# Attention softmax denominators: one second-half block is folded into the pre-summed tile by an accumulating GpSimd DMA, with the PE denominator schedule and semaphores adjusted

A Trainium2 kernel in raw Bass, reviewed for correctness before it was run.

## The reference

~~~python
import numpy as np
import jax
import jax.numpy as jnp
def _softmax(x, axis=-1):
    return jax.nn.softmax(x, axis=axis)
def _gelu(x):
    return jax.nn.gelu(x, approximate=True)
def _silu(x):
    return jax.nn.silu(x)
def _sigmoid(x):
    return jax.nn.sigmoid(x)
def _layernorm(x, axis=-1, eps=1e-05):
    m = jnp.mean(x, axis=axis, keepdims=True)
    v = jnp.var(x, axis=axis, keepdims=True)
    return (x - m) / jnp.sqrt(v + eps)
def _scatter_add(tgt, idx, src, axis=0):
    return tgt.at[idx].add(src)
def _segment_sum(src, seg, n):
    return jax.ops.segment_sum(src, seg, n)
kernel_name = 'mk_seq_preln_d1_jaxref_r2_9c740d'
def setup_inputs(seed: int=0):
    np.random.seed(seed)
    _w = jnp.asarray
    def _L0_attn_setup():
        import jax, jax.numpy as jnp
        import numpy as np
        D_MODEL, N_HEADS = (512, 16)
        D_H = D_MODEL // N_HEADS
        D_HR = D_H // 2
        D_LATENT = 128
        THETA = 10000.0
        def rope(x, theta=THETA):
            S, d = (x.shape[-2], x.shape[-1])
            inv = theta ** (-jnp.arange(0, d, 2, dtype=jnp.float32) / d)
            ang = jnp.arange(S, dtype=jnp.float32)[:, None] * inv
            cos, sin = (jnp.cos(ang), jnp.sin(ang))
            x1, x2 = (x[..., 0::2], x[..., 1::2])
            r1 = x1 * cos - x2 * sin
            r2 = x1 * sin + x2 * cos
            return jnp.stack([r1, r2], axis=-1).reshape(x.shape)
        key = jax.random.key(seed)
        ks = jax.random.split(key, 9)
        s = lambda fan_in: 1.0 / np.sqrt(fan_in)
        return {'x': jax.random.normal(ks[0], (4, 1024, D_MODEL), jnp.float32), 'W_DQ': jax.random.normal(ks[1], (D_MODEL, D_LATENT), jnp.float32) * s(D_MODEL), 'W_UQ': jax.random.normal(ks[2], (D_LATENT, N_HEADS * D_H), jnp.float32) * s(D_LATENT), 'W_QR': jax.random.normal(ks[3], (D_LATENT, N_HEADS * D_HR), jnp.float32) * s(D_LATENT), 'W_DKV': jax.random.normal(ks[4], (D_MODEL, D_LATENT), jnp.float32) * s(D_MODEL), 'W_UK': jax.random.normal(ks[5], (D_LATENT, N_HEADS * D_H), jnp.float32) * s(D_LATENT), 'W_UV': jax.random.normal(ks[6], (D_LATENT, N_HEADS * D_H), jnp.float32) * s(D_LATENT), 'W_KR': jax.random.normal(ks[7], (D_MODEL, D_HR), jnp.float32) * s(D_MODEL), 'W_O': jax.random.normal(ks[8], (N_HEADS * D_H, D_MODEL), jnp.float32) * s(N_HEADS * D_H)}
    _L0_attn_in = _L0_attn_setup()
    def _L0_ffn_setup():
        import jax, jax.numpy as jnp
        import numpy as np
        BLOCK = 16
        _GRID = jnp.array([0.0, 0.5, 1.0, 1.5, 2.0, 3.0, 4.0, 6.0], dtype=jnp.float32)
        _MID = jnp.array([0.25, 0.75, 1.25, 1.75, 2.5, 3.5, 5.0], dtype=jnp.float32)
        def fp4_quant_dequant(x):
            shape = x.shape
            xb = x.reshape(shape[:-1] + (shape[-1] // BLOCK, BLOCK))
            scale = jnp.max(jnp.abs(xb), axis=-1, keepdims=True) / 6.0
            scale = jnp.maximum(scale, jnp.float32(1e-12))
            xn = xb / scale
            idx = jnp.searchsorted(_MID, jnp.abs(xn))
            q = _GRID[idx] * jnp.sign(xn) * scale
            return q.reshape(shape)
        def fp4_linear(x, w):
            xq = fp4_quant_dequant(x)
            wq = fp4_quant_dequant(w)
            return jnp.einsum('bsk,nk->bsn', xq, wq)
        key = jax.random.key(seed)
        k1, k2, k3, k4 = jax.random.split(key, 4)
        H, I = (512, 1408)
        x = jax.random.normal(k1, (4, 2048, H), dtype=jnp.float32)
        w_gate = jax.random.normal(k2, (I, H), dtype=jnp.float32) * 0.02
        w_up = jax.random.normal(k3, (I, H), dtype=jnp.float32) * 0.02
        w_down = jax.random.normal(k4, (H, I), dtype=jnp.float32) * 0.02
        return {'x': x, 'w_gate': w_gate, 'w_up': w_up, 'w_down': w_down}
    _L0_ffn_in = _L0_ffn_setup()
    _d = {'L0_attn_x': _L0_attn_in['x'], 'L0_attn_W_DQ': _L0_attn_in['W_DQ'], 'L0_attn_W_UQ': _L0_attn_in['W_UQ'], 'L0_attn_W_QR': _L0_attn_in['W_QR'], 'L0_attn_W_DKV': _L0_attn_in['W_DKV'], 'L0_attn_W_UK': _L0_attn_in['W_UK'], 'L0_attn_W_UV': _L0_attn_in['W_UV'], 'L0_attn_W_KR': _L0_attn_in['W_KR'], 'L0_attn_W_O': _L0_attn_in['W_O'], 'L0_ffn_w_gate': _L0_ffn_in['w_gate'], 'L0_ffn_w_up': _L0_ffn_in['w_up'], 'L0_ffn_w_down': _L0_ffn_in['w_down']}
    _x0 = _d['L0_attn_x']
    _d['L0_attn_x'] = jax.random.normal(jax.random.fold_in(jax.random.key(seed), 1), (8, 1024, 512), dtype=_x0.dtype)
    del _x0
    return _d
def reference(L0_attn_x, L0_attn_W_DQ, L0_attn_W_UQ, L0_attn_W_QR, L0_attn_W_DKV, L0_attn_W_UK, L0_attn_W_UV, L0_attn_W_KR, L0_attn_W_O, L0_ffn_w_gate, L0_ffn_w_up, L0_ffn_w_down):
    def _L0_attn_ref(x, W_DQ, W_UQ, W_QR, W_DKV, W_UK, W_UV, W_KR, W_O):
        import jax, jax.numpy as jnp
        import numpy as np
        D_MODEL, N_HEADS = (512, 16)
        D_H = D_MODEL // N_HEADS
        D_HR = D_H // 2
        D_LATENT = 128
        THETA = 10000.0
        def rope(x, theta=THETA):
            S, d = (x.shape[-2], x.shape[-1])
            inv = theta ** (-jnp.arange(0, d, 2, dtype=jnp.float32) / d)
            ang = jnp.arange(S, dtype=jnp.float32)[:, None] * inv
            cos, sin = (jnp.cos(ang), jnp.sin(ang))
            x1, x2 = (x[..., 0::2], x[..., 1::2])
            r1 = x1 * cos - x2 * sin
            r2 = x1 * sin + x2 * cos
            return jnp.stack([r1, r2], axis=-1).reshape(x.shape)
        B, S, _ = x.shape
        d_qk = D_H + D_HR
        c_q = x @ W_DQ
        Qc = (c_q @ W_UQ).reshape(B, S, N_HEADS, D_H).transpose(0, 2, 1, 3)
        Qr = (c_q @ W_QR).reshape(B, S, N_HEADS, D_HR).transpose(0, 2, 1, 3)
        Qr = rope(Qr)
        c_kv = x @ W_DKV
        Kc = (c_kv @ W_UK).reshape(B, S, N_HEADS, D_H).transpose(0, 2, 1, 3)
        Kr = rope((x @ W_KR)[:, None, :, :])
        Kr = jnp.broadcast_to(Kr, (B, N_HEADS, S, D_HR))
        V = (c_kv @ W_UV).reshape(B, S, N_HEADS, D_H).transpose(0, 2, 1, 3)
        Q = jnp.concatenate([Qc, Qr], axis=-1)
        K = jnp.concatenate([Kc, Kr], axis=-1)
        scores = jnp.einsum('bhqd,bhkd->bhqk', Q, K)
        scores = jnp.clip(scores, -80.0, 80.0)
        causal = jnp.tril(jnp.ones((S, S), dtype=bool))
        scores = jnp.where(causal, scores, -jnp.inf)
        weights = jax.nn.softmax(scores / jnp.sqrt(jnp.float32(d_qk)), axis=-1)
        attn = jnp.einsum('bhqk,bhkd->bhqd', weights, V)
        attn = attn.transpose(0, 2, 1, 3).reshape(B, S, N_HEADS * D_H)
        return attn @ W_O
    def _L0_ffn_ref(x, w_gate, w_up, w_down):
        import jax, jax.numpy as jnp
        import numpy as np
        BLOCK = 16
        _GRID = jnp.array([0.0, 0.5, 1.0, 1.5, 2.0, 3.0, 4.0, 6.0], dtype=jnp.float32)
        _MID = jnp.array([0.25, 0.75, 1.25, 1.75, 2.5, 3.5, 5.0], dtype=jnp.float32)
        def fp4_quant_dequant(x):
            shape = x.shape
            xb = x.reshape(shape[:-1] + (shape[-1] // BLOCK, BLOCK))
            scale = jnp.max(jnp.abs(xb), axis=-1, keepdims=True) / 6.0
            scale = jnp.maximum(scale, jnp.float32(1e-12))
            xn = xb / scale
            idx = jnp.searchsorted(_MID, jnp.abs(xn))
            q = _GRID[idx] * jnp.sign(xn) * scale
            return q.reshape(shape)
        def fp4_linear(x, w):
            xq = fp4_quant_dequant(x)
            wq = fp4_quant_dequant(w)
            return jnp.einsum('bsk,nk->bsn', xq, wq)
        gate = fp4_linear(x, w_gate)
        y = fp4_linear(x, w_up)
        h = jax.nn.silu(gate) * y
        return fp4_linear(h, w_down)
    x = L0_attn_x
    x = x + _L0_attn_ref(_layernorm(x, axis=-1), L0_attn_W_DQ, L0_attn_W_UQ, L0_attn_W_QR, L0_attn_W_DKV, L0_attn_W_UK, L0_attn_W_UV, L0_attn_W_KR, L0_attn_W_O)
    x = x + _L0_ffn_ref(_layernorm(x, axis=-1), L0_ffn_w_gate, L0_ffn_w_up, L0_ffn_w_down)
    return x
_drawn_inputs = setup_inputs
def setup_inputs(seed=0):
    import zlib
    import numpy as np
    out = dict(_drawn_inputs(seed))
    spreads = {}
    factors = {}
    for name, (base, spread) in spreads.items():
        noise = np.random.default_rng([zlib.crc32(name.encode()), seed]).standard_normal(out[name].shape)
        drawn = base * np.exp(spread * noise) if base else spread * noise
        out[name] = jnp.asarray(drawn.astype(out[name].dtype))
    for name, factor in factors.items():
        out[name] = (out[name] * factor).astype(out[name].dtype)
    return out
~~~

## The kernel before

This version passed the check below.

Parts that the change does not touch are left out, as marked.

~~~python
from contextlib import ExitStack
import numpy as np
import concourse.bass as bass
from concourse import mybir
F32 = mybir.dt.float32
F32R = mybir.dt.float32r
I32 = mybir.dt.int32
U8 = mybir.dt.uint8
ALU = mybir.AluOpType
ACT = mybir.ActivationFunctionType
AX_X = mybir.AxisListType.X
P = 128
BANK = 512
S = 1024
D = 512
HEADS, DH, DR = 16, 32, 16
LAT = 128
DC = D // P
NI = 4
GROUPS = HEADS // NI
F = 1408
FC = F // P
QB = 16
LN_EPS = 1e-5
CLIP = 80.0
SCALE = 1.0 / float(np.sqrt(np.float32(DH + DR)))
P_MAX = float(np.exp(CLIP * SCALE))
P_MIN = float(np.exp(-CLIP * SCALE))
def rope_tables():
# ... lines 30 to 33 left out
    turn = np.tile(np.concatenate([-sin, sin]), (P // DR, 1))
    planes = [np.tile(-sin, (reps, 1)), np.tile(cos, (reps, 1)), np.tile(sin, (reps, 1)), turn]
# ... lines 36 to 38 left out
MAGIC = float(2 ** 22)
TIES = float(1.0 - 2.0 ** -23)
MIN_SCALE = float(np.float32(1e-12))
SIXTH = float(np.float32(1.0) / np.float32(6.0))
EXPONENT, TOP_MANTISSA = 0x7F800000, 0x00400000
SCALES_STEPS, ROUND_STEPS = 4, 3
# ... lines 45 to 56 left out
CODE_ZERO = 64.0
CODE_STEP = float(2 ** 23)
CODES = 4
CONSTANT_BYTES = float(np.frombuffer(bytes([64] * CODES), np.float32)[0])
# ... lines 61 to 68 left out
def fp4_round(dve, y, big, tmp, sem, base):
    bits = big.bitcast(I32)
    dve.tensor_scalar(bits, bits, EXPONENT, TOP_MANTISSA, ALU.bitwise_and, ALU.bitwise_or).then_inc(sem, 1)
    own(dve, sem, base + 1)
    dve.scalar_tensor_tensor(out=tmp, in0=big, scalar=1.5, in1=y, op0=ALU.max, op1=ALU.add).then_inc(sem, 1)
    own(dve, sem, base + 2)
    dve.scalar_tensor_tensor(out=y, in0=big, scalar=1.5, in1=tmp, op0=ALU.max, op1=ALU.subtract,
# ... lines 76 to 80 left out
FREED_BY_ACT = ["K0", "K1", "Q0", "Q1", "V0", "V1"]
FREED_BY_DVE = ["C0", "C1", "KR", "X0", "X1", "R"]
STORES1 = 14 * 16
class Front:
    def __init__(self, nc, ctx, t):
        def sb(name, shape, dt=F32):
            return ctx.enter_context(nc.sbuf_tensor("sb_" + name, shape, dt, side="right"))
        def sem(name):
            return ctx.enter_context(nc.semaphore(name))
# ... lines 90 to 95 left out
        WP = t["w_all"].shape[-1]
# ... lines 97 to 133 left out
def projections(nc, t, B, front):
    with ExitStack() as ctx:
        def sb(name, shape, dt=F32):
            return ctx.enter_context(nc.sbuf_tensor("sb_" + name, shape, dt))
        def sem(name):
            return ctx.enter_context(nc.semaphore(name))
        O_LAT, O_KR, O_UQ, O_UK, O_UV, O_QR = 0, 1024, 1536, 2048, 2560, 3072
        NW = O_QR + 256
        ring = [ctx.enter_context(nc.psum_tensor(f"p1_ring{i}", [P, 2, BANK], F32)) for i in range(RING1)]
# ... lines 143 to 167 left out
        WP = t["w_all"].shape[-1]
# ... lines 169 to 294 left out
        def _(pool):
# ... lines 296 to 312 left out
            def body(n, b, half, last):
                for k, name in enumerate(("KR", "R")):
# ... lines 315 to 320 left out
                    (freed_last if last else freed)(pool, n, name)
                    pool.tensor_tensor(a, a, b_, ALU.add).then_inc(rope_sum, 1)
                    pool.wait_ge(rope_hi, n * 2 + k + 1)
                    pool.tensor_tensor(lo, a, hi, ALU.subtract).then_inc(rope_lo, 1)
# ... lines 325 to 385 left out
        def _(dve):
# ... lines 387 to 390 left out
            def row_stats(m):
# ... lines 392 to 402 left out
                dve.tensor_scalar(negmean[:], moments[:, :, 0], -1.0, None, ALU.mult).then_inc(s_stat, 1)
                dve.tensor_scalar(vareps[:], moments[:, :, 1], LN_EPS, None, ALU.add).then_inc(s_stat, 1)
            def rest_of_x(u, where, hi_count, free_count):
                dve.wait_ge(act_hi, hi_count)
# ... lines 407 to 493 left out
        def _(pe):
# ... lines 495 to 507 left out
                return i
            def w(off):
                return (w_hi[:, off:off + P], w_lo[:, off:off + P])
            def body(n, b, half, last):
                units = units_of(last)
                for place, name in enumerate(units):
                    number = unit(n, place)
                    ps = ring[slot(units, name)]
                    if place >= RING1:
                        before = units[place - RING1]
                        (freed_last if last and before in FREED_BY_DVE else freed)(pe, n, before)
                    else:
                        freed(pe, n - 1, UNITS1[place - RING1])
                    if name[0] == "X":
                        transposes(n + 1, int(name[1]), number, slot(units, name))
                        continue
                    xt = [(xt_hi[:, c, :], xt_lo[:, c, :]) for c in range(DC)]
                    ckv, cq = ((c_hi[:, k, :], c_lo[:, k, :]) for k in range(2))
                    if name[0] == "C":
                        if name == "C0":
                            pe.wait_ge(xt_done, n + 1)
                        k = 1 - int(name[1])
                        i = three(ps[:, 0, :], [(w(O_LAT + (2 * c + k) * P), xt[c]) for c in range(DC)])
                    elif name == "KR":
                        pe.wait_ge(s_wlo, 2)
                        i = three(ps[:, 0, :], [(w(O_KR + c * P), xt[c]) for c in range(DC)])
                    elif name[0] in "KQ":
                        if name in ("K0", "Q0") and not (last and name == "Q0"):
                            (freed_last if last else freed)(pe, n, "C0" if name == "K0" else "C1")
                        off, c = (O_UK, ckv) if name[0] == "K" else (O_UQ, cq)
                        for s in range(2):
                            i = three(ps[:, s, :], [(w(off + (2 * int(name[1]) + s) * P), c)])
                    elif name == "R":
                        if last:
                            freed_last(pe, n, "C1")
                        for k in range(2):
                            i = three(ps[:, k, :], [(w(O_QR + k * P), cq)])
                    else:
                        for s in range(2):
                            tok = slice((2 * int(name[1]) + s) * P, (2 * int(name[1]) + s + 1) * P)
                            i = three(ps[:, s, :], [((ckv[0][:, tok], ckv[1][:, tok]),
                                                     (w_hi[:, O_UV:O_QR], w_lo[:, O_UV:O_QR]))])
                    i.then_inc(ps_ready, 1)
            pe.wait_ge(s_wlo, 1)
            blocks(pe, body)
RING2 = 3
PROBS = 6
HALF = S // BANK
STEPS = [(half, j, max(0, P * (j - 4 * half))) for half in range(HALF) for j in range(4 * half + 4)]
NS = len(STEPS)
LOADS2 = 4 * 16
SUMS = [(4, 5), (6, 7)]
TOTAL_STEP = NS - 1
WARM_UP = 32
TOTAL = "total"
DENOMS = [0, 1, 2, 3, 8, 9, 10, 11, TOTAL]
DENOMS_AT = {3: [0], 4: [1], 5: [2], 6: [3], 9: [8], 11: [9]}
DENOMS_NEXT = [10, 11, TOTAL]
DENOMS_HALF = 4
DENOM_STEP = 6
LATE_SLOTS = 4
FIRST_LATE = 28
LATE = {28: 7, 29: 8, 30: 9, 31: 10, 32: 2, 33: 1}
def slot_of(n):
    return LATE[n] if n >= FIRST_LATE else n % PREP_SLOTS
def used_in(n):
    return sum(slot_of(m) == slot_of(n) for m in range(n))
CHUNK = 2 * NI * S // P
class Ahead:
    def __init__(self, nc, ctx, t):
        def sb(name, shape, dt=F32):
            return ctx.enter_context(nc.sbuf_tensor("sb_" + name, shape, dt))
        def sem(name):
            return ctx.enter_context(nc.semaphore(name))
        self.ident = sb("ident3", [P, P])
        self.x1 = sb("x1", [P, 4, D])
        self.at_in = sb("at_in", [P, 2, GROUPS, P])
        self.inv_in = sb("inv_in", [P, GROUPS, P])
        self.chunk = sb("chunk", [P, CHUNK])
        self.stage = sb("stage", [P, PREP_SLOTS, D])
        self.wo_hi, self.wo_lo = (sb(f"wo_{x}", [P, GROUPS, D], F32R) for x in ("hi", "lo"))
        self.at_hi, self.at_lo = (sb(f"at_{x}", [P, GROUPS, P], F32R) for x in ("hi", "lo"))
        self.in_loaded = [sem(f"in_loaded{i}") for i in range(2)]
        self.x_loaded = [sem(f"ffn_x_loaded{i}") for i in range(2)]
        self.loads = [sem(f"prep_loaded{i}") for i in range(PREP_SLOTS + LATE_SLOTS)]
        self.pv_done = sem("pv_done")
        self.denoms_done = sem("denoms_done")
        self.ps_od = ctx.enter_context(nc.psum_tensor("ps_od", [P, 2, BANK], F32))
        self.s_id = sem("prep_ident")
        self.s_wo = sem("prep_wo")
        self.s_wo_hi = sem("prep_wo_hi")
        self.s_wo_lo = sem("prep_wo_lo")
        self.inv_loaded = sem("inv_loaded")
        self.at_divided = sem("at_divided")
        self.chunk_loaded = sem("chunk_loaded")
        self.chunk_inverted = sem("chunk_inverted")
        self.chunk_stored = sem("chunk_stored")
        self.at_rounded = sem("at_rounded")
        self.at_rest = sem("at_rest")
        self.at_v = t["at"].rearrange("(b g) p (j q) -> b j p g q", g=GROUPS, q=P)
        self.x_v = t["x"].rearrange("b (j p) d -> b j p d", p=P)
        self.dn, self.dinv = t["dn"], t["dinv"]
        self.inv_v = t["dinv"].rearrange("a p c -> (a p c)").rearrange("(b g i j q) -> b j i g q", g=GROUPS, i=NI, q=P,
                                                                      j=TILES)
        self.mats = [t["wq_all"].rearrange("a b c -> (a b c)")[m * F * D:(m + 1) * F * D]
                     .rearrange("(r c) -> r c", c=(D, D, F)[m]) for m in range(3)]
        self.jobs = [(m, r, 0, D) for m in range(2) for r in range(FC)]
        self.jobs += [(2, r, a, b - a) for r in range(DC) for a, b in SLICES]
    def load_tile(self, sp, b, j):
        i = j % 2
        b, j = (b + 1, j - TILES) if j >= TILES else (b, j)
        sp.dma_start(self.at_in[:, i], self.at_v[b, j]).then_inc(self.in_loaded[i], 16)
    def load_x(self, sp, b, j):
# ... lines 621 to 633 left out
    def load_chunk(self, sp, a):
        sp.dma_start(self.chunk[:], self.dn[a]).then_inc(self.chunk_loaded, 16)
    def invert_chunk(self, dve):
        dve.reciprocal(self.chunk[:], self.chunk[:]).then_inc(self.chunk_inverted, 1)
    def store_chunk(self, sp, a):
        sp.dma_start(self.dinv[a], self.chunk[:]).then_inc(self.chunk_stored, 16)
    def load_job(self, sp, n, to):
        m, r, a, w = self.jobs[n]
        sp.dma_start(to[:, 0:w], self.mats[m][r * P:(r + 1) * P, a:a + w]).then_inc(self.loads[slot_of(n)], 16)
def attention(nc, t, B, front, ahead):
    with ExitStack() as ctx:
        def sb(name, shape, dt=F32):
            return ctx.enter_context(nc.sbuf_tensor("sb_" + name, shape, dt))
        def sem(name):
            return ctx.enter_context(nc.semaphore(name))
        scores = [ctx.enter_context(nc.psum_tensor(f"scores{i}", [P, 2, BANK], F32)) for i in range(RING2)]
        ps_o, ps_d = ahead.ps_od[:, 0, :], ahead.ps_od[:, 1, :]
        bound, ones, s_cst = front.bound, front.ones, front.s_cst
        split0 = [sb(f"{x}0", [P, S], F32R) for x in ("k_hi", "k_lo", "q_hi", "q_lo")]
        split1 = [sb(f"{x}1", [P, S], F32R) for x in ("k_hi", "k_lo", "q_hi", "q_lo")]
        low_probs = sb("probs", [P, PROBS - 2, NI, BANK])
        high_probs = front.r_out.rearrange("p h s c t -> p h (s c) t")
        k_hi, k_lo, q_hi, q_lo = ([split0[x], split1[x]] for x in range(4))
        kq_raw = front.kq_raw
        qr = [front.qr, sb("qr1", [P, S], F32R)]
        kr_hi = [front.kr_hi, sb("kr_hi1", [P, S], F32R)]
        kr_lo = [front.kr_lo, sb("kr_lo1", [P, S], F32R)]
        v_sb = [front.v, sb("v1", [P, S // P, P])]
        added = front.v_out
        o_sb = sb("o", [P, HALF, BANK])
        d_sb = sb("d", [P, BANK])
        WP = t["w_all"].shape[-1]
        w_in, w_sb, w_big, w_tmp = front.piece_in, front.piece_y, front.piece_big, front.piece_tmp
        w_amax, w_scale, w_inv = front.piece_amax, front.piece_scale, front.piece_inv
        w_loaded = sem("w_loaded2")
        w_scaled = sem("w_scaled")
        w_y = sem("w_y")
        w_magic = sem("w_magic")
        w_rounded = sem("w_rounded")
        w_done = sem("w_done")
        w_stored = sem("w_stored2")
        raw_loaded = front.raw_loaded
        raw_rounded = sem("raw_rounded")
        raw_split = sem("raw_split")
        loaded = front.loaded
        half_stored = STORES1 * (B + 1)
        sc_ready = sem("sc_ready")
        sc_free = sem("sc_free")
        clipped = sem("clipped")
        summed = sem("summed")
        pv_done = ahead.pv_done
        denoms_done = ahead.denoms_done
        o_free = sem("o_free")
        d_free = sem("d_free")
        total = sem("total")
        at_stored = [sem(f"at_stored{h}") for h in range(HALF)]
        d_stored = [sem(f"d_stored{h}") for h in range(HALF)]
        dn_v = t["dn"].rearrange("a p c -> (a p c)").rearrange("(g i q) -> g i q", i=NI, q=S)
        G2 = 2 * B
        def probs(k):
            k = k % PROBS
            return low_probs[:, k] if k < PROBS - 2 else high_probs[:, k - (PROBS - 2)]
        def groups(eng, body):
            body(0, 0, True, False)
            body(0, 1, False, False)
            if G2 > 2:
                with eng.Fori(1, G2 - 1, 1) as it2:
                    body(it2, 0, False, False)
                    body(it2, 1, False, False)
            body(G2 - 1, 0, False, False)
            body(G2 - 1, 1, False, True)
        def following(it2, s):
            return (it2, 1) if s == 0 else (it2 + 1, 0)
        def preceding(it2, s):
            return (it2, 0) if s == 1 else (it2 - 1, 1)
        def step_no(it2, s, k):
            return it2 * (2 * NS) + (s * NS + k)
        def half_no(it2, s, half):
            return it2 * 4 + (2 * s + half)
        def sums(it2, s, n):
            return it2 * (4 * len(SUMS)) + (s * len(SUMS) + n) * 2
        def denom_no(it2, s, n):
            return it2 * (2 * len(DENOMS)) + (s * len(DENOMS) + n)
        def totals(it2, s):
            return it2 * 4 + s * 2
        block = ctx.enter_context(nc.Block())
        @block.sync
        def _(sp):
            def load_raw(it2, s):
                g = it2 * 2 + s
                sp.wait_ge(raw_split, g * 2 + 2)
                front.load_raw(sp, g)
            def load(it2, s):
                g = it2 * 2 + s
                for hl, kr in enumerate((kr_hi, kr_lo)):
                    front.load_key(sp, hl, it2, loaded[s], kr[s])
                front.load_values(sp, g, loaded[s], v_sb[s])
                front.load_queries(sp, g, loaded[s], qr[s])
            def load_piece(it2):
                sp.dma_start(w_in[:], t["w_all"][2 * B + it2]).then_inc(w_loaded, 16)
            def store_piece(it2):
                sp.wait_ge(w_done, it2 + 1)
                sp.dma_start(t["wq_all"][2 * B + it2], w_sb[:]).then_inc(w_stored, 16)
            def store(it2, s, half):
                sp.wait_ge(o_free, half_no(it2, s, half) + 2)
                sp.dma_start(t["at"][it2 * 2 + s, :, half * BANK:(half + 1) * BANK],
                             o_sb[:, half, :]).then_inc(at_stored[half], 16)
                sp.wait_ge(d_free, half_no(it2, s, half) + 2)
                sp.dma_start(dn_v[it2 * 2 + s, :, half * BANK:(half + 1) * BANK],
                             d_sb[0:P:DH, :]).then_inc(d_stored[half], 16)
            front.store_rope(sp, B - 1, 1)
            front.store_values(sp, B - 1, 1)
            front.store_piece(sp, 2 * B - 1)
            load_raw(0, 1)
            load_piece(0)
            for h in range(HALF):
                sp.wait_ge(front.stored[h], half_stored)
            load(0, 1)
            def body(it2, s, first, last):
                if not first:
                    store(*preceding(it2, s), 1)
                    if not last:
                        sp.wait_ge(pv_done, step_no(it2, s, 0) + PROBS)
                        load(*following(it2, s))
                if s == 1 and not (isinstance(it2, int) and it2 == 0):
                    sp.wait_ge(ahead.chunk_stored, it2 * 16 + 16)
                    for h in range(HALF):
                        sp.wait_ge(d_stored[h], it2 * 32 + 16)
                    ahead.load_chunk(sp, it2 - 1)
                if not (isinstance(it2, int) and it2 == G2 - 1):
                    load_raw(it2 + 1, s)
                if last:
                    sp.dma_start(ahead.ident[:], t["ident"]).then_inc(ahead.s_id, 16)
                    sp.dma_start(ahead.x1[:], t["W_O"].rearrange("(c p) n -> p c n", p=P)).then_inc(ahead.s_wo, 16)
                    for h in range(HALF):
                        sp.wait_ge(at_stored[h], 16 * (GROUPS + 1))
                    ahead.load_tile(sp, 0, 0)
                    sp.wait_ge(ahead.chunk_stored, 4 * 16)
                    ahead.load_inverse(sp, 0, 0)
                    ahead.load_tile(sp, 0, 1)
                    for n in range(PREP_SLOTS):
                        ahead.load_job(sp, n, ahead.stage[:, n])
                    sp.wait_ge(ahead.at_divided, 1)
                    ahead.load_inverse(sp, 0, 1)
                store(it2, s, 0)
                if s == 1 and not (isinstance(it2, int) and it2 == 0):
                    sp.wait_ge(ahead.chunk_inverted, it2)
                    ahead.store_chunk(sp, it2 - 1)
                if s == 0:
                    if not (isinstance(it2, int) and it2 == G2 - 1):
                        sp.wait_ge(w_y, it2 + 1)
                        load_piece(it2 + 1)
                else:
                    store_piece(it2)
            groups(sp, body)
            sp.wait_ge(w_stored, 16 * (G2 + 1))
            for h in range(HALF):
                sp.wait_ge(at_stored[h], 16 * (2 * G2 + 1 - h))
                sp.wait_ge(d_stored[h], 16 * (2 * G2 + 1 - h))
            sp.wait_ge(ahead.chunk_stored, 16 * (G2 + 1))
        @block.gpsimd
        def _(pool):
            ahead.divide_tile(pool, 0, 16 * NI, 16)
        @block.scalar
        def _(act):
            act.sem_inc(sc_free, RING2)
            act.sem_inc(o_free, 1)
            act.sem_inc(d_free, 1)
            act.sem_inc(ahead.chunk_stored, 32)
            def round_raw(it2, s, k):
                act.wait_ge(raw_loaded, it2 * 64 + (s * 32 + 32))
                act.copy((k_hi, q_hi)[k][s][:], kq_raw[:, k]).then_inc(raw_rounded, 1)
            for h in range(HALF):
                act.sem_inc(at_stored[h], 16)
                act.sem_inc(d_stored[h], 16)
            act.sem_inc(w_stored, 16)
            def exponentials(it2, s, k, first, between=None):
                number = step_no(it2, s, k)
                off = STEPS[k][2]
                if first and PROBS - 2 <= k < PROBS:
                    act.wait_ge(front.stored[k - (PROBS - 2)], half_stored)
                act.wait_ge(pv_done, number + 1)
                if k >= PROBS and k - PROBS in DENOMS:
                    act.wait_ge(denoms_done, denom_no(it2, s, DENOMS.index(k - PROBS) + 1))
                if k < PROBS and k - PROBS + NS in DENOMS and not first:
                    act.wait_ge(denoms_done, denom_no(*preceding(it2, s), DENOMS.index(k - PROBS + NS) + 1))
                for n, x in enumerate(SUMS):
                    if k - PROBS in x:
                        act.wait_ge(summed, sums(it2, s, n + 1))
                    if k - PROBS + NS in x and not first:
                        act.wait_ge(summed, sums(*preceding(it2, s), n + 1))
                for pair in range(2):
                    act.wait_ge(sc_ready, number * 2 + (pair + 1))
                    act.activation(probs(k)[:, 2 * pair:2 * pair + 2, off:BANK],
                                   scores[(2 * k + pair) % RING2][:, :, off:BANK], ACT.Exp,
                                   scale=SCALE).then_inc(sc_free, 1)
                    if pair == 0 and between is not None:
                        copy_out(*between)
            def copy_denominators(it2, s, half):
                act.wait_ge(denoms_done, denom_no(it2, s, len(DENOMS) if half else DENOMS_HALF))
                act.wait_ge(d_stored[1 - half], it2 * 32 + (s * 16 + 16 + 16 * half))
                act.copy(d_sb[:], ps_d).then_inc(d_free, 1)
            def copy_out(it2, s, half):
                act.wait_ge(pv_done, step_no(it2, s, NS if half else 4) + PROBS)
                act.wait_ge(at_stored[half], it2 * 32 + (s * 16 + 16))
                act.copy(o_sb[:, half, :], ps_o).then_inc(o_free, 1)
            round_raw(0, 0, 0)
            round_raw(0, 0, 1)
            exponentials(0, 0, 0, True)
            def body(it2, s, first, last):
                for k in range(NS):
                    between = None
                    if k == 0 and not first:
                        between = (*preceding(it2, s), 1)
                    if k == 4:
                        between = (it2, s, 0)
                    if k + 1 < NS:
                        exponentials(it2, s, k + 1, first, between)
                    elif not last:
                        exponentials(*following(it2, s), 0, False)
                    if k == 0 and not first:
                        copy_denominators(*preceding(it2, s), 1)
                    if k == DENOM_STEP:
                        copy_denominators(it2, s, 0)
                    if k in (1, 2) and not last:
                        round_raw(*following(it2, s), k - 1)
                    if k == 2 and s == 1:
                        act.wait_ge(w_y, it2 + 1)
                        act.mul(w_big[:], w_sb[:], MAGIC).then_inc(w_magic, 1)
                    if last and 7 <= k < 7 + GROUPS:
                        if k == 7:
                            act.wait_ge(ahead.s_wo, 16)
                        act.copy(ahead.wo_hi[:, k - 7], ahead.x1[:, k - 7]).then_inc(ahead.s_wo_hi, 1)
                    if last and k == 9:
                        act.wait_ge(ahead.at_divided, 1)
                        act.copy(ahead.at_hi[:], ahead.at_in[:, 0]).then_inc(ahead.at_rounded, 1)
            groups(act, body)
        @block.vector
        def _(dve):
            dve.wait_ge(s_cst, 3)
            def clip(it2, s, k):
                number = step_no(it2, s, k)
                half, j, off = STEPS[k]
                dve.wait_ge(sc_free, number * 2 + (2 + RING2))
                if j >= 4 * half:
                    pr = probs(k)[:, :, off:off + P]
                    i = dve.scalar_tensor_tensor(out=pr, in0=pr, scalar=P_MIN,
                                                 in1=bound[:].unsqueeze(1).to_broadcast([P, NI, P]),
# ... lines 882 to 885 left out
                if off_rest < BANK:
                    pr = probs(k)[:, :, off_rest:BANK]
                    i = dve.tensor_scalar(pr, pr, P_MAX, P_MIN, ALU.min, ALU.max)
                i.then_inc(clipped, 1)
            def add_up(it2, s, n, pair, first):
                a, b = SUMS[n]
                own(dve, clipped, step_no(it2, s, b) + 1)
                if not first:
                    dve.wait_ge(denoms_done, denom_no(it2, s, 0))
                heads = slice(2 * pair, 2 * pair + 2)
                dve.tensor_tensor(added[:, n, heads], probs(a)[:, heads], probs(b)[:, heads],
                                  ALU.add).then_inc(summed, 1)
            def add_sums(it2, s, pair):
                own(dve, summed, sums(it2, s, 1) + (pair + 1))
                heads = slice(2 * pair, 2 * pair + 2)
                dve.tensor_tensor(added[:, 0, heads], added[:, 0, heads], added[:, 1, heads], ALU.add).then_inc(total, 1)
            def rest_of_raw(it2, s, k):
                dve.wait_ge(raw_rounded, it2 * 4 + (s * 2 + k + 1))
# ... lines 904 to 913 left out
            def body(it2, s, first, last):
# ... lines 915 to 917 left out
                w_bits = w_big[:].bitcast(I32)
                for k in range(NS):
                    if k + 1 < NS:
                        clip(it2, s, k + 1)
                    elif not last:
# ... lines 923 to 937 left out
                    elif k == 4 and s == 1:
# ... lines 939 to 941 left out
                        dve.scalar_tensor_tensor(out=w_tmp[:], in0=w_big[:], scalar=1.5, in1=w_sb[:], op0=ALU.max,
                                                 op1=ALU.add).then_inc(w_rounded, 1)
                    elif k == 2 and s == 0:
                        own(dve, w_scaled, scaled + 2)
# ... lines 946 to 970 left out
                            dve.wait_ge(ahead.chunk_loaded, it2 * 16)
                            ahead.invert_chunk(dve)
                    elif k == 10:
                        add_sums(it2, s, 1)
                    elif k == 11 and s == 0:
                        own(dve, w_scaled, scaled + 4)
                        if first:
                            dve.wait_ge(front.piece_stored, 16 * (2 * B + 1))
                        dve.wait_ge(w_stored, it2 * 16 + 16)
                        dve.tensor_tensor(w, blocks_of(w_in[:]), spread(w_inv[:], WP // QB), ALU.mult).then_inc(w_y, 1)
                    elif k == 11:
                        own(dve, w_rounded, rounded + 3)
                        dve.tensor_tensor(w, w, spread(w_scale[:], WP // QB), ALU.mult).then_inc(w_done, 1)
                    if last and k >= NS - GROUPS:
                        rest_of_wo(k - (NS - GROUPS))
            groups(dve, body)
        @block.tensor
        def _(pe):
            pe.sem_inc(pv_done, PROBS)
            pe.wait_ge(s_cst, 3)
            for n in range(WARM_UP):
                pe.matmul(ps_d[0:DH, 0:DH], ones[:], bound[:, 0:DH], start=True, stop=True)
            def score(it2, s, k):
                number = step_no(it2, s, k)
                half, j, off = STEPS[k]
                if k == 0:
                    pe.wait_ge(loaded[s], it2 * LOADS2 + LOADS2)
                    pe.wait_ge(raw_split, it2 * 4 + (s * 2 + 2 + 2))
                keys = slice(j * P, (j + 1) * P)
                queries = slice(half * BANK + off, (half + 1) * BANK)
                rounds = [(k_hi, q_hi), (k_lo, q_hi), (k_hi, q_lo), (kr_hi, qr), (kr_lo, qr)]
                pe.wait_ge(sc_free, number * 2 + 2)
                for n, (key, query) in enumerate(rounds):
                    for i in range(NI):
                        rows = slice(DH * i, DH * i + DH)
                        mm = pe.matmul(scores[(2 * k + i // 2) % RING2][:, i % 2, off:BANK], key[s][rows, keys],
                                       query[s][rows, queries], start=(n == 0), stop=(n == len(rounds) - 1))
                        if n == len(rounds) - 1 and i % 2 == 1:
                            mm.then_inc(sc_ready, 1)
            def weigh(it2, s, k):
                number = step_no(it2, s, k)
                half, j, off = STEPS[k]
                pe.wait_ge(clipped, number + 1)
                if j == 0:
                    pe.wait_ge(o_free, half_no(it2, s, half) + 1)
                last = j == 4 * half + 3
                for i in range(NI):
                    rows = slice(DH * i, DH * i + DH)
                    mm = pe.matmul(ps_o[rows, off:BANK], v_sb[s][:, j, rows], probs(k)[:, i, off:BANK],
                                   start=(j == 0), stop=last)
                mm.then_inc(pv_done, 1)
            def denominators(it2, s, k):
                n = DENOMS.index(k)
                half = int(n >= DENOMS_HALF)
                if k == TOTAL:
                    pe.wait_ge(total, totals(it2, s) + 2)
                    src, off = added[:, 0], 0
                else:
                    pe.wait_ge(clipped, step_no(it2, s, k) + 1)
                    src, off = probs(k), STEPS[k][2]
                start = n in (0, DENOMS_HALF)
                if start:
                    pe.wait_ge(d_free, half_no(it2, s, half) + 1)
                for i in range(NI):
                    mm = pe.matmul(ps_d[DH * i:DH * i + DH, off:BANK], ones[:], src[:, i, off:BANK], start=start,
                                   stop=n in (DENOMS_HALF - 1, len(DENOMS) - 1))
                mm.then_inc(denoms_done, 1)
            score(0, 0, 0)
            def body(it2, s, first, last):
                for k in range(NS):
                    if k + 1 < NS:
                        score(it2, s, k + 1)
                    elif not last:
                        score(*following(it2, s), 0)
                    if k > 0:
                        weigh(it2, s, k - 1)
                    elif not first:
                        weigh(*preceding(it2, s), NS - 1)
                        for x in DENOMS_NEXT:
                            denominators(*preceding(it2, s), x)
                    for x in DENOMS_AT.get(k, ()):
                        denominators(it2, s, x)
            groups(pe, body)
            weigh(G2 - 1, 1, NS - 1)
            for x in DENOMS_NEXT:
                denominators(G2 - 1, 1, x)
RING3 = 4
UNITS3 = ["WO", "HT0", "G0", "HT1", "G1", "G2", "XT", "DN"]
UNITS3_BEFORE = ["WO", "XT"]
UNITS3_FIRST = [u for u in UNITS3 if u not in ("HT0", "HT1", "DN")]
UNITS3_LAST = [u for u in UNITS3 if u not in ("WO", "XT")]
UNITS3_AFTER = ["HT0", "HT1", "DN"]
TILES = S // P
UNROLL3 = 4
PREP_SLOTS = 7
GATE_JOBS = 2 * FC
SLICES = [(0, 512), (512, 1024), (1024, F)]
HT_CHUNKS = [(0, 8), (8, FC)]
X_STEPS = SCALES_STEPS + 1 + ROUND_STEPS
def feed_forward(nc, t, B, ahead):
    with ExitStack() as ctx:
        def sb(name, shape, dt=F32):
            return ctx.enter_context(nc.sbuf_tensor("sb_" + name, shape, dt))
        def sem(name):
            return ctx.enter_context(nc.semaphore(name))
        ring = [ctx.enter_context(nc.psum_tensor(f"p3_ring{i}", [P, 2, BANK], F32)) for i in range(RING3 - 1)]
        ring.append(ahead.ps_od)
        ident, x1, at_in, stage = ahead.ident, ahead.x1, ahead.at_in, ahead.stage
        wo_hi, wo_lo, at_hi, at_lo = ahead.wo_hi, ahead.wo_lo, ahead.at_hi, ahead.at_lo
        in_loaded, at_rounded, at_rest = ahead.in_loaded, ahead.at_rounded, ahead.at_rest
        wg_hi, wg_lo = (sb(f"wg_{x}", [P, 2, DC, F], F32R) for x in ("hi", "lo"))
# ... lines 1082 to 1112 left out
        amax, x_scale, x_inv = (sb(f"x_{n}", [P, D // QB]) for n in ("amax", "scale", "inv"))
        all_weighed = PROBS + B * GROUPS * NS
        all_denoms = B * GROUPS * len(DENOMS)
        h_inv = sb("h_inv", [P, F // QB])
        h_scale = sb("h_scale", [P, 3 * (P // CODES)])
# ... lines 1118 to 1449 left out
        def _(dve):
# ... lines 1451 to 1454 left out
            def residual(q, r, it):
                ps = read_out(*it, "WO")
                dve.wait_ge(ahead.x_loaded[r % 2], count(q, r // 2 * 2, 8, 16))
                x = x1[:, r % 4, :]
                dve.tensor_tensor(x, ps[:, 0, :], x, ALU.add).then_inc(ps_free, 1)
                own(dve, ps_free, number(*it, "WO") + RING3 + 1)
                dve.bn_stats(stats[:], x).then_inc(ln_steps, 1)
# ... lines 1462 to 1464 left out
                own(dve, ln_steps, count(q, r, 3, 2))
                dve.tensor_scalar(vareps[:], moments[:, 1:2], LN_EPS, None, ALU.add).then_inc(ln_steps, 1)
            def x_to_y(q, r):
                n = count(q, r, X_STEPS)
# ... lines 1469 to 1519 left out
            def result(q, r):
                ps = read_out(q, r + 1, "DN")
                x = x1[:, r % 4, :]
                dve.tensor_tensor(x, ps[:, 0, :], x, ALU.add).then_inc(ps_free, 1)
            def rest_of_job(n):
                d_hi, d_lo = split_at(n)
# ... lines 1526 to 1590 left out
        def _(pe):
# ... lines 1592 to 1594 left out
            PASSES = ((0, 0), (0, 1), (1, 0))
# ... lines 1596 to 1680 left out
def latent_attention_block(nc, x, w_dq, w_uq, w_qr, w_dkv, w_uk, w_uv, w_kr, w_o, w_all, ident, rope, out):
    B = x.shape[0]
    def scratch(name, shape):
        return nc.dram_tensor(name, shape, F32, kind="Internal").ap()
# ... lines 1685 to 1698 left out
_INS = ["L0_attn_x", "L0_attn_W_DQ", "L0_attn_W_UQ", "L0_attn_W_QR", "L0_attn_W_DKV", "L0_attn_W_UK",
        "L0_attn_W_UV", "L0_attn_W_KR", "L0_attn_W_O"]
_FFN = ["L0_ffn_w_gate", "L0_ffn_w_up", "L0_ffn_w_down"]
def kernel(**inputs):
# ... lines 1703 to 1713 left out
    args = [nc.dram_tensor(name, a.shape, _mybir.dt.from_np(a.dtype), kind="ExternalInput").ap()
            for name, a in arrays.items()]
    out = nc.dram_tensor("out_0_dram", inputs["L0_attn_x"].shape, F32, kind="ExternalOutput").ap()
# ... lines 1717 to 1720 left out
~~~

## The change

The change takes one more ones-matmul group off the PE per attention group. Probability block 8 is no longer multiplied by `ones` on its own. An accumulating DMA from the GpSimd queue adds it into `added[:, 0]`, which already holds the sum of blocks 4 to 7, and the `TOTAL` matmul then covers all five blocks. `fifth_added` tells the PE that the sum is complete and tells ScalarE that the probability slot may be reused.

~~~diff
--- before.py
+++ after.py
@@ -559,11 +559,12 @@
 SUMS = [(4, 5), (6, 7)]
 TOTAL_STEP = NS - 1
 WARM_UP = 32
 TOTAL = "total"
-DENOMS = [0, 1, 2, 3, 8, 9, 10, 11, TOTAL]
-DENOMS_AT = {3: [0], 4: [1], 5: [2], 6: [3], 9: [8], 11: [9]}
-DENOMS_NEXT = [10, 11, TOTAL]
+DENOMS = [0, 1, 2, 3, TOTAL, 9, 10, 11]
+DENOMS_AT = {3: [0], 4: [1], 5: [2], 6: [3]}
+FIFTH = 8
+DENOMS_NEXT = [TOTAL, 9, 10, 11]
 DENOMS_HALF = 4
 DENOM_STEP = 6
 LATE_SLOTS = 4
 FIRST_LATE = 28
@@ -685,8 +686,11 @@
         denoms_done = ahead.denoms_done
         o_free = sem("o_free")
         d_free = sem("d_free")
         total = sem("total")
+        fifth_added = sem("fifth_added")
+        sums_seen = sem("sums_seen")
+        passed = sb("passed", [P, 1])
         at_stored = [sem(f"at_stored{h}") for h in range(HALF)]
         d_stored = [sem(f"d_stored{h}") for h in range(HALF)]
         dn_v = t["dn"].rearrange("a p c -> (a p c)").rearrange("(g i q) -> g i q", i=NI, q=S)
         G2 = 2 * B
@@ -792,8 +796,16 @@
                 sp.wait_ge(d_stored[h], 16 * (2 * G2 + 1 - h))
             sp.wait_ge(ahead.chunk_stored, 16 * (G2 + 1))
         @block.gpsimd
         def _(pool):
+            pool.memset(passed[:], 0.0).then_inc(sums_seen, 1)
+            pool.wait_ge(sums_seen, 1)
+            def body(it2, s, first, last):
+                pool.wait_ge(clipped, step_no(it2, s, FIFTH) + 1)
+                pool.wait_ge(total, totals(it2, s) + 2)
+                pool.tensor_tensor(passed[:], passed[:], passed[:], ALU.add).then_inc(sums_seen, 1)
+                pool.dma_start(added[:, 0], probs(FIFTH), accum_op=ALU.add).then_inc(fifth_added, 16)
+            groups(pool, body)
             ahead.divide_tile(pool, 0, 16 * NI, 16)
         @block.scalar
         def _(act):
             act.sem_inc(sc_free, RING2)
@@ -821,8 +833,11 @@
                     if k - PROBS in x:
                         act.wait_ge(summed, sums(it2, s, n + 1))
                     if k - PROBS + NS in x and not first:
                         act.wait_ge(summed, sums(*preceding(it2, s), n + 1))
+                if k - PROBS + NS == FIFTH and not first:
+                    before = preceding(it2, s)
+                    act.wait_ge(fifth_added, before[0] * 32 + (before[1] * 16 + 16))
                 for pair in range(2):
                     act.wait_ge(sc_ready, number * 2 + (pair + 1))
                     act.activation(probs(k)[:, 2 * pair:2 * pair + 2, off:BANK],
                                    scores[(2 * k + pair) % RING2][:, :, off:BANK], ACT.Exp,
@@ -1022,9 +1037,9 @@
             def denominators(it2, s, k):
                 n = DENOMS.index(k)
                 half = int(n >= DENOMS_HALF)
                 if k == TOTAL:
-                    pe.wait_ge(total, totals(it2, s) + 2)
+                    pe.wait_ge(fifth_added, it2 * 32 + (s * 16 + 16))
                     src, off = added[:, 0], 0
                 else:
                     pe.wait_ge(clipped, step_no(it2, s, k) + 1)
                     src, off = probs(k), STEPS[k][2]
~~~

## The check

The check is the build for the chip, then a run in the instruction-level simulator with its race detector on. The run must end, and the outputs must be finite and agree with the reference within bounds. The ways it can end:

A. it passes
B. a data race: two accesses to the same memory (SBUF, PSUM or DRAM) that nothing orders, a PSUM bank conflict among them
C. a semaphore race: a wait that different increments can meet, or an increment or clear that is not ordered with a wait and can change what the wait sees
D. deadlock or hang: instructions wait on each other for ever, whether the build finds the cycle, the simulator stops, or the run times out
E. NaN or inf turns up in an output or on the way
F. wrong values: finite, but they differ from the reference by more than the check allows
G. a read of memory that was never written or still holds another tile's data, or an access out of bounds
H. the build refuses the kernel: no space, an operand or instruction that the hardware rules do not allow, or a check of the builder such as low-precision accumulation
I. the chip stops the program with an error

## The review, before the run

**Sizes.** B = 8, so `G2` = 16 and there are 32 groups of 12 steps. Block 8 is half 1, j = 4, `off` = 0. It lies in slot 8 % 6 = 2 of `low_probs`.

**DMA operands, safe.** `probs(FIFTH)` and `added[:, 0]` are both [128, 4, 512], with block 8 full width. The Trainium skill's DMA page ("DMA: Bandwidth & Descriptors") allows accumulation only on DMAs issued from GpSimd, and this one is. A row is 2048 elements, which does not exceed the CCE limit given there.

**`added[:, 0]`, ordered.** DVE writes it, and the pool waits `total` ≥ `totals + 2`. The DMA adds, and the PE waits `fifth_added`. The next `add_up` waits `denoms_done` ≥ `denom_no(it2, s, 0)`, which covers all eight matmul groups of the group before. Only one accumulating DMA is ever in flight, so the 16-per-group counts on `fifth_added` are unambiguous.

**Slot 2, ordered.** Its next writer is step 2 of the following group. There `k - PROBS + NS == FIFTH` holds, and ScalarE waits `before[0] * 32 + (before[1] * 16 + 16)`. That gives 16 for (0,1) and `it2 * 32` for (it2,0), which is right. `pv_done` still covers `weigh`.

**PSUM flags, safe.** `TOTAL` is index 4 = `DENOMS_HALF`, so it carries `start` with `off` 0 and covers all 512 columns. Block 11 is index 7 and carries `stop`. Every `denom_no` scales with `len(DENOMS)` = 8. The waits for blocks 9 to 11 fall on steps 3 to 5 of the next group.

**`passed`.** From the second trip on it is read and written with no wait on `sums_seen`. Each Q7 core touches only its own partitions in order, and the value stays 0. A strict detector could still object, so this is a small risk.

**Pool program order, the least trusted place.** The pool's only job used to be `ahead.divide_tile(pool, 0, 16 * NI, 16)`, which could run as soon as its inputs arrived. It now sits behind `groups(pool, body)`, so it cannot start until the pool has passed the waits of the last group (15,1). Those waits include `pool.wait_ge(total, totals(it2, s) + 2)`, which is 15·4 + 2 + 2 = 64.

A consumer of the division, ScalarE, lies inside that same last group, and DVE depends on it:

- ScalarE, with `last and k == 9`, runs `act.wait_ge(ahead.at_divided, 1)`. By then it has issued the exponentials of step 10. Those of step 11 come at its k = 10, after this wait.
- DVE at k = 10 first calls `clip(it2, s, 11)` and only then `add_sums(it2, s, 1)`. Step 11 has number 15·24 + 12 + 11 = 383, so the clip waits `sc_free` ≥ 383·2 + 5 = 771. ScalarE has supplied 3 + 2·383 = 769 after step 10, and the missing two come from the step 11 exponentials.
- `total` therefore stays at 63 at most: 62 from the earlier groups and one from pair 0. The pool needs 64.

The cycle closes as follows:

1. ScalarE waits for `at_divided`.
2. `at_divided` waits for the pool to leave its last body.
3. The pool waits for `total` = 64.
4. `total` waits for DVE's pair 1, which sits behind `clip(11)`.
5. `clip(11)` waits for ScalarE's step 11.

No other visible code in this block performs the division. SP also stops on `sp.wait_ge(ahead.at_divided, 1)`, and the PE stops for lack of clipped blocks. The earlier 31 groups have no `at_divided` wait and run through. Before the change the pool had no wait on `total`, so the cycle did not exist.

**Space and semaphores.** One [128, 1] tile and two semaphores are added, which is unlikely to exceed a limit.

**Numerics.** Only the order of the fp32 sums changes.

Chances: A 5%, B 6%, C 2%, D 80%, E 1%, F 1%, G 1%, H 3%, I 1%.

Forecast: D.

## The result

The version failed with a data race.

~~~text
RaceCondition: Single-core race (core 0)
READ(sb_passed) without proper synchronization with prior op WRITE(sb_passed) which is Pool instruction #107, but this READ is only synchronized with Pool instructions through #106.
Prior Instruction I-1948 :  PL TensorTensor wait:S[total]>=2 out=[dt.float32@sb_passed_set:[[1, 128], [1, 1]]] in=[dt.float32@sb_passed_set:[[1, 128], [1, 1]], dt.float32@sb_passed_set:[[1, 128], [1, 1]]] op=AluOpType.add  update:S[sums_seen]++1
Current Instruction I-1952 :  PL TensorTensor wait:S[total]>=4 out=[dt.float32@sb_passed_set:[[1, 128], [1, 1]]] in=[dt.float32@sb_passed_set:[[1, 128], [1, 1]], dt.float32@sb_passed_set:[[1, 128], [1, 1]]] op=AluOpType.add  update:S[sums_seen]++1
~~~

## The repair

A later version passed the same check. Against the failing version:

~~~diff
--- before.py
+++ after.py
@@ -794,24 +794,26 @@
             for h in range(HALF):
                 sp.wait_ge(at_stored[h], 16 * (2 * G2 + 1 - h))
                 sp.wait_ge(d_stored[h], 16 * (2 * G2 + 1 - h))
             sp.wait_ge(ahead.chunk_stored, 16 * (G2 + 1))
         @block.gpsimd
         def _(pool):
             pool.memset(passed[:], 0.0).then_inc(sums_seen, 1)
             pool.wait_ge(sums_seen, 1)
             def body(it2, s, first, last):
+                if last:
+                    ahead.divide_tile(pool, 0, 16 * NI, 16)
                 pool.wait_ge(clipped, step_no(it2, s, FIFTH) + 1)
                 pool.wait_ge(total, totals(it2, s) + 2)
+                own(pool, sums_seen, it2 * 2 + (s + 1))
                 pool.tensor_tensor(passed[:], passed[:], passed[:], ALU.add).then_inc(sums_seen, 1)
                 pool.dma_start(added[:, 0], probs(FIFTH), accum_op=ALU.add).then_inc(fifth_added, 16)
             groups(pool, body)
-            ahead.divide_tile(pool, 0, 16 * NI, 16)
         @block.scalar
         def _(act):
             act.sem_inc(sc_free, RING2)
             act.sem_inc(o_free, 1)
             act.sem_inc(d_free, 1)
             act.sem_inc(ahead.chunk_stored, 32)
             def round_raw(it2, s, k):
                 act.wait_ge(raw_loaded, it2 * 64 + (s * 32 + 32))
                 act.copy((k_hi, q_hi)[k][s][:], kq_raw[:, k]).then_inc(raw_rounded, 1)
~~~

## Which parts matter

Each of these was run through the same check:

- only the part of the repair at lines 803 to 805 (from `pool.wait_ge(clipped, step_no(it2, s, FIFTH) + 1)`) of the failing version: failed with a data race ("RaceCondition: Single-core race (core 0) / READ(sb_inv_in) without proper synchronization with prior op WRITE(sb_inv_in) that updates inv_loaded to 80, but this READ only waited on inv_loaded >= 64. The prior op is SDMA packets on HWDGE queue of SP (qSPDynamicHW) engines 0,1,2,3,4,5,6,7,8,9,10,11,12,13,14,15 (#688 on engine 0). / Prior Instruction I-1924 :  SP DMACopy wait:S[at_divided]>=1 out=[dt.float32@sb_inv_in_set:[[512, 32], [128, 4], [1, 128]]] in=[dt.float32@dinv_set+128:[[0, 32], [4096, 4], [1, 128]]] queue=qSPDynamicHW mode=Copy oob_is_err=True")
- only the part of the repair at lines 808 to 808 (from `ahead.divide_tile(pool, 0, 16 * NI, 16)`) of the failing version: failed with a data race, as before

## Why

**The fault.** The new pool body reads and writes `passed` on every trip and does not wait for its own previous write:

`pool.tensor_tensor(passed[:], passed[:], passed[:], ALU.add).then_inc(sums_seen, 1)`

The only wait on `sums_seen` is `pool.wait_ge(sums_seen, 1)`, before the trips begin. It covers the memset, which is the first increment. Every trip then adds one increment that nothing waits for.

**How the message arises.** `groups` calls `body(0, 0, True, False)` and then `body(0, 1, False, False)`.

- Trip (0,0) waits `total` ≥ `totals(0, 0) + 2` = 2. That is the prior instruction, "PL TensorTensor wait:S[total]>=2". Its read is safe, because the memset was waited for.
- Trip (0,1) waits `total` ≥ 0 + 2 + 2 = 4. That is the current instruction, "wait:S[total]>=4". It reads what trip (0,0) wrote. To be ordered it needs `sums_seen` ≥ 2, but the pool has waited only for 1.

The waits on `clipped` and `total` do not cover that write. Through `denoms_done` and `fifth_added` the wait on `total` reaches back to the DMA of trip (0,0), but no wait stands between that trip's add and its DMA. The detector therefore reports the prior write as Pool instruction #107, with synchronization only through #106. The race appears on the first trip where it can.

**What cures it.** The line is `own(pool, sums_seen, it2 * 2 + (s + 1))`. Before trip (it2, s) the increments number one for the memset plus `it2 * 2 + s`, so the wait asks for exactly the previous trip's completion: 1, 2, 3 and so on. The body of `own` is left out, but in the lines shown it stands as a wait on a semaphore that the same engine raises. This is a real ordering and not a way round the check.

**The part runs.** The part at lines 803 to 805 covers two insertions: `if last:` with `divide_tile`, and the `own` line. With it, the race on `passed` is gone. The `divide_tile` insertion is emitted only on the last trip, so it cannot order trip (0,1). The `own` line did that.

That run then failed on `sb_inv_in` because the old trailing `divide_tile` was still there. The tile was divided in the last trip, `at_divided` reached 1, and SP refilled `inv_in` through `ahead.load_inverse(sp, 0, 1)`. The second division had waited only for `16 * NI` = 64 on `inv_loaded`, while a DMA of the refill takes it to 80. This fault comes from applying half of the move; the failing version has one such call in this block.

Removing line 808 alone failed with the race as before, so the placement of `divide_tile` has nothing to do with this message.

**What the move is for.** By the code shown, the trailing call also sits behind a deadlock in group (15,1). In code order, ScalarE's wait on `at_divided` at k == 9 comes before its step 11 exponentials. DVE's `clip` of step 11 comes before `add_sums(it2, s, 1)`. The pool's wait for `total` ≥ 64 comes before `divide_tile`. So ScalarE waits for the pool, the pool for DVE, and DVE for ScalarE. Moving the call ahead of the last trip's waits breaks this cycle.

**Not settled.** The race stopped the failing version first, so the hang was never observed. A version with only the `own` line was not run. Dropping `passed` altogether was not run either, and nothing shown says whether its add is needed ahead of the DMA.

## On a chip

The race itself should not change any output on a chip: by the code, `passed` holds 0 after the memset that is waited for, each add gives 0 + 0, and in the lines shown nothing else reads it. The Trainium skill's "GPSIMD Engine Reference" adds that stale reads between consecutive Pool instructions concern partitions written by a different core, while here each core works on its own 16. The deadlock read from the code in the last group would be a separate harm on a chip (not run).

## The review in hindsight

The review named the exact place: "From the second trip on it is read and written with no wait on `sums_seen`." It then wrote "Each Q7 core touches only its own partitions in order, and the value stays 0. A strict detector could still object, so this is a small risk", and gave B 6%.

That step weighed whether the values could go wrong. The check runs a race detector, which asks only whether the read is ordered after the write. The code gave two signs that program order would not count. The pool waits with `pool.wait_ge(sums_seen, 1)` for its own memset, yet the increment of each trip is waited for nowhere. The same kernel also puts an `own(dve, ...)` wait before same-engine reads, for example `own(dve, summed, sums(it2, s, 1) + (pair + 1))` in `add_sums`.

The second slip was order in time. The forecast deadlock lies in group (15,1), where the pool waits for `total` ≥ 64. The unordered read lies in trip (0,1), where it waits for `total` ≥ 4. Asked what fails first, the earlier trip had to be closed before the later one could decide.

The deadlock chain still agrees with the code, and the repair moves `divide_tile` ahead of the waits it named. No run isolates it.

## What to carry to other kernels

When an instruction inside a loop reads what the same engine wrote on the trip before, look for a wait that covers that write (here one on its own semaphore) with a count that grows each trip, or an explicit drain; a single wait ahead of the loop covers only the first trip. A harmless value does not excuse the missing wait, because the race detector checks ordering and not results. When a change holds two suspects, place each on its trip, since the run stops at the one it meets first. When a call is moved, its old place has to go in the same edit: keeping both `divide_tile` calls made a new race here.
